# A change to a kernel

A Trainium2 kernel in raw Bass. Each change is traced through the code before it is run; then its result is given, and at the end why.

## The inputs

From the reference program:

~~~python
kernel_name = 'mk_conv_preact_d4_conv_nhwc32_r2_df3bb2'
~~~

The reference program's inputs, by name, type and shape:

~~~text
x: float32 [32, 32, 32, 32]
L0_conv_weight: float32 [1, 32, 32, 32, 32, 9]
L0_conv_bias_p: float32 [1, 32, 32, 32]
L0_conv_gamma: float32 [32]
L0_conv_beta: float32 [32]
L1_conv_weights: float32 [32, 32, 32, 32, 3, 3]
L2_conv_weight: float32 [1, 32, 32, 32, 32, 9]
L2_conv_bias_p: float32 [1, 32, 32, 32]
L2_conv_gamma: float32 [32]
L2_conv_beta: float32 [32]
L3_conv_weight: float32 [32, 32, 560, 32]
L3_conv_idx_a: int32 [496]
L3_conv_idx_b: int32 [496]
~~~

## The kernel

This version passes the check below. Parts that the changes do not touch are left out, as marked.

~~~python
from contextlib import ExitStack
import concourse.bass as bass
from concourse import mybir
F32 = mybir.dt.float32
F16 = mybir.dt.float16
BF16 = mybir.dt.bfloat16
I32 = mybir.dt.int32
ALU = mybir.AluOpType
ACT = mybir.ActivationFunctionType
X = mybir.AxisListType.X
P = 128
B = C = H = W = 32
G = 4
V = 32 // G
U = 32
ROW = V * B
STATE = U * ROW
TAPS = 3
# ... lines 19 to 28 stand in the diff
GN_EPS = 1e-5
BN_EPS = 1e-5
HALF_SCALE = 1024.0
PAIRS = W * (W - 1) // 2
FEATS = 2 * W + PAIRS
FT = 5
FP = FEATS // FT
C4 = 4
NK = V * C // C4
POS = G * C4
FCOL = POS * B
W3CHUNK = FT * POS * W
def build(nc, x, w_conv, bias, gamma_beta, w_mix, mats, sel_rows, sel_index, is_linear, out):
    ctx = ExitStack()
    with ctx:
        def sb(name, shape, dt):
            return ctx.enter_context(nc.sbuf_tensor(name, shape, dt))
        def sem(name):
            return ctx.enter_context(nc.semaphore(name))
        def sems(name, n):
            return [sem(f"{name}{i}") for i in range(n)]
        state_a = sb("state_a", [P, STATE], F32)
        state_b = sb("state_b", [P, STATE], F32)
# ... lines 52 to 58 stand in the diff
        wring = sb("wring", [P, RING, CHUNK], F32)
        signs = sb("signs", [P, 2, CHUNK], F16)
        bias_sb = [sb(f"bias{m}", [P, U * V], F32) for m in range(2)]
# ... lines 62 to 76 stand in the diff
        linear = sb("linear", [FP, FT], F32)
        parts = work[0:KC, :].bitcast(BF16).rearrange("p (g n) -> p g n", g=G)
        feats = [state_b[0:FP, n * FT * FCOL:(n + 1) * FT * FCOL].rearrange("p (t n) -> p t n", t=FT) for n in range(2)]
        xn = [state_b[:, i * 1024:(i + 1) * 1024] for i in range(V)]
        thirds = signs[:, :, :].bitcast(BF16).rearrange("p s (k n) -> p s k n", k=3)
        left = state_b[0:FP, 7168:7168 + 2 * FCOL].rearrange("p (s n) -> p s n", s=2)
# ... lines 83 to 90 stand in the diff
        w_in = sems("w_in", RING)
        signs_made = sem("signs_made")
        abs_made = sem("abs_made")
        conv_done = sem("conv_done")
        bank_free = sem("bank_free")
        window_in = sems("window_in", 2)
# ... lines 97 to 102 stand in the diff
        norm_made = sems("norm_made", 3)
# ... lines 104 to 113 stand in the diff
        relu_total = sems("relu_total", 2)
        inverse = sem("inverse")
        root = sem("root")
        dve_chain = sem("dve_chain")
        act_chain = sem("act_chain")
        transposed = sem("transposed")
        t_hi = sem("t_hi")
        t_rest = sem("t_rest")
        t_mid = sem("t_mid")
        t_lo = sem("t_lo")
        parts_out = sems("parts_out", 2)
        parts_in = sem("parts_in")
        gathered = sem("gathered")
        left_made = sem("left_made")
        feats_made = sem("feats_made")
        mixed = sem("mixed")
        result_made = sem("result_made")
        out_sem = sem("out_sem")
        block = ctx.enter_context(nc.Block())
        states = [(state_a, state_b), (state_a, state_b), (state_b, state_a)]
        def rows(t, c):
            return t[:, c * CU * ROW:(c + 1) * CU * ROW]
        @block.sync
        def _(sp):
            def load_weights(layer, u, slot):
                if layer < 3:
                    sp.dma_start(wring[0:KC, slot, :], w_conv[layer][u]).then_inc(w_in[slot], 16)
# ... lines 141 to 155 stand in the diff
            zi = zeros.bitcast(I32)
            for edge in (0, PAD - 1):
                sp.dma_start(image[:, edge, :, :].rearrange("c v b -> c (v b)"), zi).then_inc(border_in, 16)
                sp.dma_start(image[:, 1:PAD - 1, edge, :],
                             zi[:, 0:U * B].rearrange("c (u b) -> c u b", u=U)).then_inc(border_in, 16)
            sp.wait_ge(border_in, 64)
            for layer in range(3):
# ... lines 163 to 181 stand in the diff
                    else:
                        sp.wait_ge(signs_made, U * (layer // 2) + u + 1)
                        sp.wait_ge(abs_made, U * (layer // 2) + u + 1)
                with sp.Fori(0, U // RING - 1) as it:
                    for s in range(RING):
                        slot_used(it * RING + s)
                        load_weights(layer, it * RING + s + RING, s)
                        if s % 2:
                            sp.wait_ge(conv_done, it * RING + (U * layer + s + 1))
# ... lines 191 to 194 left out
            def load_mix(k, slot):
                sp.wait_ge(mixed, k + (1 - RING))
                load_weights(3, k, slot)
            for i in range(V):
                n = i % 2
                sp.wait_ge(t_lo, i + 1)
                sp.dma_start(parts_dram[:, :, :, i, :].rearrange("g w k n -> (g w) k n"),
                             thirds[:, n, :, :]).then_inc(parts_out[n], 16)
                sp.wait_ge(parts_out[n], 16 * (i // 2 + 1))
                for k in range(3):
                    sp.dma_start(parts[k * W:(k + 1) * W, :, i * C * B:(i + 1) * C * B],
                                 parts_dram[:, :, k, i, :].rearrange("g w n -> w g n")).then_inc(parts_in, 16)
            with sp.Fori(1, NK // RING) as it:
                for s in range(RING):
                    load_mix(it * RING + s, s)
# ... lines 210 to 216 stand in the diff
                pool.dma_start(dst, src).then_inc(consts_in, 16)
            with pool.Fori(0, NK // 4) as it:
# ... lines 219 to 225 stand in the diff
            def link(ins):
                chain[0] += 1
                ins.then_inc(act_chain, 1)
            def square(layer):
# ... lines 230 to 275 stand in the diff
                act.activation(norm[:, i * 1024:(i + 1) * 1024], state_a[:, i * 1024:(i + 1) * 1024],
                               ACT.Square).then_inc(squares[3], 1)
            take_root(rstd[:, 0:B], tmp_a[:, 0:B], 6)
            for i in range(V):
                n = i % 2
                act.wait_ge(xn_made[3], i + 1)
                if i >= 2:
                    act.wait_ge(parts_out[n], 16 * (i // 2))
                act.activation(thirds[:, n, 0, :], xn[i], ACT.Copy).then_inc(t_hi, 1)
                act.wait_ge(t_rest, i + 1)
                act.activation(thirds[:, n, 1, :], xn[i], ACT.Copy).then_inc(t_mid, 1)
            with act.Fori(0, NK // 2) as it:
                for g in range(2 * FT):
                    act.wait_ge(gathered, it * (2 * FT) + g + 1)
                    act.activation(left[:, g % 2, :], psum[0:FP, 2 + g % 2, :], ACT.Copy).then_inc(left_made, 1)
        @block.vector
        def _(dve):
            chain = [0]
            def link(ins):
                chain[0] += 1
                ins.then_inc(dve_chain, 1)
                dve.wait_ge(dve_chain, chain[0])
            def inverse_root(out, var, tmp, eps, nth):
                link(dve.tensor_scalar(var, var, eps, None, ALU.add))
                dve.reciprocal(tmp, var).then_inc(inverse, 1)
                dve.wait_ge(root, nth)
                link(dve.tensor_tensor(tmp, out, out, ALU.mult))
                link(dve.tensor_tensor(tmp, tmp, var, ALU.mult))
# ... lines 304 to 313 stand in the diff
                return t.rearrange("p (u k b) -> p u b k", u=U // 2, b=B)
            for layer in range(3):
# ... lines 316 to 369 stand in the diff
                        with dve.Fori(0, V // RING) as half:
                            for s in range(RING):
                                dve.wait_ge(conv_done, half * RING + (U * layer + wg * V + s + 1))
                                for g in range(G):
                                    res = scratch[g * C:(g + 1) * C, bass.ds((half * RING + (wg * V + s)) * ROW, ROW)]
# ... lines 375 to 424 stand in the diff
                dve.tensor_reduce(sc[:, 13:14], relu_sums[:, :], X, ALU.add).then_inc(relu_red[m], 1)
                dve.wait_ge(relu_total[m], 1)
                link(dve.tensor_scalar(sc[:, 14:15], psum[:, 4, 24:25], 1.0 / (BN_COUNT * C), None, ALU.mult))
                for c in range(NCHUNK):
                    dve.scalar_tensor_tensor(rows(st, c), rows(scratch, c), sc[:, 14:15], rows(st, c),
                                             ALU.mult, ALU.add).then_inc(state_done[layer], 1)
            dve.wait_ge(state_done[2], NCHUNK)
            old = state_b[:, :].rearrange("p (w i b) -> p i b w", w=W, b=B)
            for i in range(V):
# ... lines 434 to 447 stand in the diff
            m_op, r_op = (t.unsqueeze(1).to_broadcast([P, C, B]) for t in (mn, rs))
            for i in range(V + 2):
                if i < V:
                    t = xn[i].rearrange("p (c b) -> p c b", b=B)
                    link(dve.tensor_tensor(t, state_a[:, i * 1024:(i + 1) * 1024].rearrange("p (c b) -> p c b", b=B),
                                           m_op, ALU.subtract))
                    dve.tensor_tensor(t, t, r_op, ALU.mult).then_inc(xn_made[3], 1)
                if 1 <= i <= V:
                    dve.wait_ge(xn_made[3], i)
                    dve.wait_ge(t_hi, i)
                    dve.tensor_tensor(xn[i - 1], xn[i - 1], thirds[:, (i - 1) % 2, 0, :], ALU.subtract).then_inc(t_rest, 1)
                if i >= 2:
                    dve.wait_ge(t_rest, i - 1)
                    dve.wait_ge(t_mid, i - 1)
                    dve.tensor_tensor(thirds[:, i % 2, 2, :], xn[i - 2], thirds[:, i % 2, 1, :],
                                      ALU.subtract).then_inc(t_lo, 1)
            def products(k, n):
                for t in range(FT):
                    dve.wait_ge(left_made, k * FT + (t + 1))
                    dve.scalar_tensor_tensor(feats[n][:, t, :], psum[0:FP, 4 + (n * FT + t) % 2, :], linear[:, t:t + 1],
                                             left[:, (n * FT + t) % 2, :], ALU.add, ALU.mult).then_inc(feats_made, 1)
# ... lines 469 to 475 stand in the diff
                add_result(it * 2, 0)
                products(it * 2 + 2, 0)
                add_result(it * 2 + 1, 1)
            products(NK - 1, 1)
            add_result(NK - 2, 0)
# ... lines 481 to 523 stand in the diff
                    continue
# ... lines 525 to 540 stand in the diff
                for side in range(2):
                    last = pe.matmul(psum[0:FP, 2 + 2 * side + bank, :], sel[:, side, t * FP:(t + 1) * FP], cols,
                                     start=True, stop=True)
# ... lines 544 to 556 stand in the diff
                n = s % 2
                pe.wait_ge(w_in[s], fill)
                for t in range(FT):
                    if ahead:
                        pe.wait_ge(feats_made, k * FT + (FT + t - 1))
# ... lines 562 to 574 left out
def _rearranged(np, inputs):
    x = inputs["x"]
    xs = x.reshape(B, C, H, G, V).transpose(3, 1, 2, 4, 0).reshape(P, STATE)
# ... lines 578 to 584 stand in the diff
    b2 = inputs["L2_conv_bias_p"].reshape(C, G, V, W).transpose(1, 0, 3, 2).reshape(P, U * V)
    gb = np.stack([np.tile(inputs[n], G) for n in
                   ("L0_conv_gamma", "L0_conv_beta", "L2_conv_gamma", "L2_conv_beta")], axis=1)
    w3 = inputs["L3_conv_weight"].reshape(C // C4, C4, G, V, FT, FP, W)
    w3 = w3.transpose(3, 0, 5, 4, 1, 2, 6).reshape(NK, FP, W3CHUNK)
    p = np.arange(P)
    mats = np.stack([p[:, None] // C == p // C, np.ones((P, P), bool), p[:, None] % C == p % C,
# ... lines 592 to 615 left out
~~~

## The check

Each version is built for the chip and then run in the instruction-level simulator with its race detector on. The run must end, and the outputs must be finite and agree with the reference within bounds. A version can fail by a data race, a semaphore race, a deadlock, NaN or inf, wrong values, a read of memory that it has not written, or a refusal by the build. The simulator fills memory that was never written with NaN and refuses most reads of bytes that still belong to an earlier tile.

## Change 1, to the kernel above

~~~diff
--- before.py
+++ after.py
@@ -19,10 +19,10 @@
 KC = TAPS * C
 CHUNK = V * G * TAPS * C
 PAD = U + 2
-SLOTS = V + 2
 UC = 2
 RING = 4
-NCHUNK = 4
+ACT_ABS = 512
+NCHUNK = 8
 CU = U // NCHUNK
 GN_COUNT = C * H * 2
 BN_COUNT = B * H * W
@@ -52,7 +52,7 @@
         work = sb("work", [P, 2 * STATE], F32)
         norm = work[:, 0:STATE]
         norm16 = norm.bitcast(F16)
-        WIN = G * UC * SLOTS * B
+        WIN = UC * PAD * B
         window = [work[0:KC, STATE + n * WIN:STATE + (n + 1) * WIN] for n in range(2)]
         zeros = work[0:C, STATE:STATE + PAD * B]
         sel_i = work[0:KC, 0:2 * FEATS].bitcast(I32).rearrange("p (s n) -> p s n", s=2)
@@ -62,15 +62,17 @@
         gb_sb = sb("gb_sb", [P, 4], F32)
         mats_sb = sb("mats_sb", [P, 4, P], F32)
         in_quadrant, everywhere, same_channel, same_pair = (mats_sb[:, n, :] for n in range(4))
-        red = sb("red", [P, 2, 512], F32)
-        mean = sb("mean", [P, 512], F32)
-        rstd = sb("rstd", [P, 512], F32)
-        tmp_a = sb("tmp_a", [P, 512], F32)
-        tmp_b = sb("tmp_b", [P, 512], F32)
-        abs_sums = sb("abs_sums", [P, U], F32)
+        stats = sb("stats", [P, 6, 512], F32)
+        red = stats[:, 0:2, :]
+        mean, rstd, tmp_a, tmp_b = (stats[:, n, :] for n in range(2, 6))
+        u_sums = stats[:, 0:2, :].rearrange("p s n -> p (s n)")
+        u_squares = stats[:, 2:4, :].rearrange("p s n -> p (s n)")
+        u_squared = [tmp_a[:, 0:ROW], tmp_b[:, 0:ROW]]
+        abs_sums = sb("abs_sums", [P, 2 * U], F32)
+        row_sums = sb("row_sums", [P, U * V], F32)
+        square_sums = sb("square_sums", [P, U], F32)
         abs_sum = sb("abs_sum", [P, 1], F32)
-        sc = sb("sc", [P, 16], F32)
-        bst = sb("bst", [P, STATE // 512, 6], F32)
+        sc = sb("sc", [P, 32], F32)
         relu_sums = sb("relu_sums", [P, NCHUNK], F32)
         sel = sb("sel", [KC, 2, FEATS], BF16)
         row_id = sb("row_id", [KC, 1], F32)
@@ -83,8 +85,9 @@
         psum = ctx.enter_context(nc.psum_tensor("psum", [P, 8, 512], F32))
         image = nc.dram_tensor("image", (C, PAD, PAD, B), I32, kind="Internal").ap()
         parts_dram = nc.dram_tensor("parts_dram", (G, W, 3, V, C * B), BF16, kind="Internal").ap()
-        x_in = sem("x_in")
+        x_in = sems("x_in", NCHUNK)
         consts_in = sem("consts_in")
+        mats_in = sem("mats_in")
         zeros_set = sem("zeros_set")
         border_in = sem("border_in")
         sel_made = sem("sel_made")
@@ -97,6 +100,8 @@
         image_in = [sems(f"image_in{l}_", NCHUNK) for l in range(3)]
         squares = sems("squares", 4)
         gn_red = sems("gn_red", 4)
+        gn_acc = sems("gn_acc", 4)
+        gn_acc_read = sems("gn_acc_read", 4)
         gn_sums = sems("gn_sums", 4)
         xn_made = sems("xn_made", 4)
         hi_made = sems("hi_made", 3)
@@ -104,10 +109,12 @@
         state_done = sems("state_done", 4)
         abs_red = sems("abs_red", 2)
         abs_total = sems("abs_total", 2)
-        bn_mean_in = sems("bn_mean_in", 2)
-        bn_mean = sems("bn_mean", 2)
-        bn_var_in = sems("bn_var_in", 2)
-        bn_var = sems("bn_var", 2)
+        rows_summed = sem("rows_summed")
+        rows_squared = sem("rows_squared")
+        u_row_squared = sem("u_row_squared")
+        u_row_summed = sem("u_row_summed")
+        bn_sums_in = sems("bn_sums_in", 2)
+        bn_sums = sems("bn_sums", 2)
         bn_affine = sems("bn_affine", 2)
         relu_made = sems("relu_made", 2)
         relu_red = sems("relu_red", 2)
@@ -141,15 +148,13 @@
                 else:
                     sp.dma_start(wring[0:FP, slot, 0:W3CHUNK], w_mix[u]).then_inc(w_in[slot], 16)
             def load_window(n, u):
-                dst = window[n].bitcast(I32).rearrange("p (g u n) -> p g u n", g=G, u=UC)
                 for tap in range(TAPS):
-                    src = image[:, bass.ds(u + tap, UC), :, :]
-                    for g in range(G):
-                        sp.dma_start(dst[tap * C:(tap + 1) * C, g, :, :],
-                                     src[:, :, g * V:g * V + SLOTS, :].rearrange("c u s b -> c u (s b)")
-                                     ).then_inc(window_in[n], 16)
+                    sp.dma_start(window[n][tap * C:(tap + 1) * C, :].bitcast(I32),
+                                 image[:, bass.ds(u + tap, UC), :, :].rearrange("c u v b -> c (u v b)")
+                                 ).then_inc(window_in[n], 16)
             for c in range(NCHUNK):
-                sp.dma_start(rows(state_a, c), rows(x, c)).then_inc(x_in, 16)
+                sp.dma_start(rows(state_a, c), rows(x, c)).then_inc(x_in[c], 16)
+            sp.dma_start(mats_sb[:, :, :], mats).then_inc(mats_in, 16)
             for s in range(RING):
                 load_weights(0, s, s)
             sp.wait_ge(zeros_set, 1)
@@ -163,19 +168,21 @@
                 ni = norm.bitcast(I32).rearrange("p (u n) -> p u n", u=U)
                 if layer:
                     for n in range(2):
-                        sp.wait_ge(window_in[n], 16 * TAPS * G * 8 * layer)
+                        sp.wait_ge(window_in[n], 16 * TAPS * 8 * layer)
+                    sp.wait_ge(conv_done, U * layer)
                 for c in range(NCHUNK):
                     sp.wait_ge(norm_made[layer], c + 1)
                     for g in range(G):
                         sp.dma_start(image[:, 1 + c * CU:1 + (c + 1) * CU, 1 + g * V:1 + (g + 1) * V, :]
                                      .rearrange("c u v b -> c u (v b)"),
                                      ni[g * C:(g + 1) * C, c * CU:(c + 1) * CU, :]).then_inc(image_in[layer][c], 16)
-                for c in range(NCHUNK):
+                    if c == 1:
+                        for d in range(2):
+                            sp.wait_ge(image_in[layer][d], 16 * G)
+                        load_window(0, 0)
+                        load_window(1, UC)
+                for c in range(2, NCHUNK):
                     sp.wait_ge(image_in[layer][c], 16 * G)
-                if layer:
-                    sp.wait_ge(conv_done, U * layer)
-                load_window(0, 0)
-                load_window(1, UC)
                 def slot_used(u):
                     if layer == 1:
                         sp.wait_ge(conv_done, U * layer + u + 1)
@@ -210,7 +217,7 @@
         @block.gpsimd
         def _(pool):
             pool.memset(zeros, 0.0).then_inc(zeros_set, 1)
-            for n, (dst, src) in enumerate([(mats_sb[:, :, :], mats), (gb_sb[:, :], gamma_beta),
+            for n, (dst, src) in enumerate([(gb_sb[:, :], gamma_beta),
                                             (bias_sb[0][:, :], bias[0]), (bias_sb[1][:, :], bias[1]),
                                             (sel_i, sel_index), (row_id[:, :], sel_rows),
                                             (linear[:, :], is_linear)]):
@@ -219,7 +226,7 @@
                 pool.wait_ge(result_made, it * 4 + 4)
                 pool.dma_start(out[:, bass.ds(it * 512, 512)], state_a[:, bass.ds(it * 512, 512)]).then_inc(out_sem, 16)
             pool.wait_ge(out_sem, 16 * (NK // 4))
-        CONSTS = 16 * 7
+        CONSTS = 16 * 6
         @block.scalar
         def _(act):
             chain = [0]
@@ -230,46 +237,61 @@
                 st, scratch = states[layer]
                 for c in range(NCHUNK):
                     if layer == 0:
-                        act.wait_ge(x_in, 64)
+                        act.wait_ge(x_in[c], 16)
                     else:
-                        act.wait_ge(*(state_done[0], c + 1) if layer == 1 else (bank_free, RING + 2 * U))
+                        act.wait_ge(state_done[0], c + 1)
                     act.activation(rows(scratch, c), rows(st, c), ACT.Square).then_inc(squares[layer], 1)
             def take_root(out, inv, nth):
                 act.wait_ge(inverse, nth)
                 act.activation(out, inv, ACT.Sqrt).then_inc(root, 1)
             for layer in range(3):
                 st, scratch = states[layer]
-                square(layer)
+                if layer < 2:
+                    square(layer)
                 n_stat = ROW if layer < 2 else 512
                 take_root(rstd[:, 0:n_stat], tmp_a[:, 0:n_stat], 2 * layer + 1 - layer // 2)
                 if layer == 1:
+                    with act.Fori(0, U // 2) as it:
+                        for s in range(2):
+                            act.wait_ge(bank_free, it * 2 + (RING + U * layer + s + 1))
+                            act.wait_ge(u_row_summed, it * 2 + s)
+                            act.activation(u_squared[s], scratch[:, bass.ds((it * 2 + s) * ROW, ROW)],
+                                           ACT.Square).then_inc(u_row_squared, 1)
                     continue
                 m = layer // 2
                 hi = norm16.rearrange("p (u v k b) -> p u v k b", u=U, v=V, k=2)[:, :, :, 0, :]
                 t = scratch[:, :].rearrange("p (u v b) -> p u v b", u=U, v=V)
                 for c in range(NCHUNK):
                     act.wait_ge(xn_made[layer], c + 1)
-                    for h in range(2):
-                        us = slice(c * CU + h * CU // 2, c * CU + (h + 1) * CU // 2)
-                        act.activation(hi[:, us], t[:, us], ACT.Copy).then_inc(hi_made[layer], 1)
-                for u in range(2):
+                    us = slice(c * CU, (c + 1) * CU)
+                    act.activation(hi[:, us], t[:, us], ACT.Copy).then_inc(hi_made[layer], 1)
+                def take_signs(u, col, s):
+                    act.activation(tmp_a[0:KC, 0:ACT_ABS], wring[0:KC, s, CHUNK - ACT_ABS:CHUNK], ACT.Abs,
+                                   accum_out=abs_sums[0:KC, col])
+                    act.activation(signs[0:KC, s % 2, :], wring[0:KC, s, :], ACT.Sign).then_inc(signs_made, 1)
+                def square_row(u, col):
+                    act.wait_ge(bank_free, u + (RING + U * layer + 1))
+                    act.activation(tmp_b[:, 0:ROW], scratch[:, bass.ds(u * ROW, ROW)], ACT.Square,
+                                   accum_out=square_sums[:, col]).then_inc(rows_squared, 1)
+                for u in range(RING):
                     act.wait_ge(w_in[u], 16 * (8 * layer + 1))
-                    if m:
-                        act.wait_ge(conv_done, U * layer)
-                    act.activation(signs[0:KC, u, :], wring[0:KC, u, :], ACT.Sign).then_inc(signs_made, 1)
-                for u in range(2, RING):
-                    act.wait_ge(w_in[u], 16 * (8 * layer + 1))
-                    act.wait_ge(conv_done, U * layer + u - 1)
-                    act.activation(signs[0:KC, u % 2, :], wring[0:KC, u, :], ACT.Sign).then_inc(signs_made, 1)
+                    if u >= 2 or m:
+                        act.wait_ge(conv_done, U * layer + max(u - 1, 0))
+                    take_signs(u, slice(U + u, U + u + 1), u)
+                    if u >= 2:
+                        square_row(u - 2, slice(u - 2, u - 1))
                 with act.Fori(1, U // RING) as it:
                     for s in range(RING):
                         act.wait_ge(w_in[s], it * 16 + 16 * (8 * layer + 1))
                         act.wait_ge(conv_done, it * RING + (U * layer + s - 1))
-                        act.activation(signs[0:KC, s % 2, :], wring[0:KC, s, :], ACT.Sign).then_inc(signs_made, 1)
+                        take_signs(it * RING + s, bass.ds(it * RING + (U + s), 1), s)
+                        square_row(it * RING + (s - 2), bass.ds(it * RING + (s - 2), 1))
+                for u in range(U - 2, U):
+                    square_row(u, slice(u, u + 1))
                 take_root(sc[:, 11:12], sc[:, 15:16], 2 + 3 * m)
-                act.wait_ge(bn_affine[m], 2)
                 for c in range(NCHUNK):
-                    act.activation(rows(scratch, c), rows(scratch, c), ACT.Relu, scale=sc[:, 4:5], bias=sc[:, 5:6],
+                    act.wait_ge(bn_affine[m], c + 1)
+                    act.activation(rows(scratch, c), rows(scratch, c), ACT.Relu,
                                    accum_out=relu_sums[:, c:c + 1]).then_inc(relu_made[m], 1)
             for i in range(V):
                 act.wait_ge(transposed, i + 1)
@@ -304,10 +326,6 @@
                 link(dve.tensor_scalar(tmp, tmp, -0.5, 1.5, ALU.mult, ALU.add))
                 link(dve.tensor_tensor(out, out, tmp, ALU.mult))
             dve.memset(sc[:, :], 0.0).then_inc(bank_free, RING)
-            dve.wait_ge(consts_in, CONSTS)
-            for side in range(2):
-                dve.tensor_scalar(sel[:, side, :], sel_i[:, side, :], row_id[:, 0:1], None,
-                                  ALU.is_equal).then_inc(sel_made, 1)
             def pairs_of_v(t):
                 return t.rearrange("p (u r) -> p r u", r=ROW)
             def pairs_of_u(t):
@@ -316,54 +334,48 @@
                 st, scratch = states[layer]
                 by_v = layer < 2
                 n_stat = ROW if by_v else 512
-                def reduce(side, t):
-                    if by_v:
-                        dve.tensor_reduce(red[:, side, 0:ROW], pairs_of_v(t), X, ALU.add).then_inc(gn_red[layer], 1)
-                    else:
-                        dve.tensor_reduce(red[:, side, :].rearrange("p (u b) -> p u b", b=B), pairs_of_u(t), X,
-                                          ALU.add).then_inc(gn_red[layer], 1)
-                if layer == 0:
-                    dve.wait_ge(x_in, 64)
-                elif layer == 1:
-                    dve.wait_ge(state_done[0], NCHUNK)
-                else:
-                    dve.wait_ge(bank_free, RING + 2 * U)
-                reduce(0, st[:, :])
-                dve.wait_ge(squares[layer], NCHUNK)
-                reduce(1, scratch[:, :])
+                mn, rs, ta, tb = (t[:, 0:n_stat] for t in (mean, rstd, tmp_a, tmp_b))
+                if by_v:
+                    dve.wait_ge(squares[layer], NCHUNK)
+                    dve.tensor_reduce(red[:, 1, 0:ROW], pairs_of_v(scratch[:, :]), X, ALU.add).then_inc(gn_red[layer], 1)
+                    dve.wait_ge(gn_acc[layer], 1)
+                    dve.tensor_copy(red[:, 0, 0:ROW], psum[:, 4, 0:ROW]).then_inc(gn_red[layer], 1)
                 dve.wait_ge(gn_sums[layer], 1)
-                sums = psum[:, 4, 0:n_stat]
-                sums2 = psum[:, 5, 0:n_stat]
-                mn, rs, ta, tb = (t[:, 0:n_stat] for t in (mean, rstd, tmp_a, tmp_b))
-                link(dve.tensor_scalar(mn, sums, 1.0 / GN_COUNT, None, ALU.mult))
+                sums = psum[:, 5, 0:n_stat]
+                sums2 = psum[:, 6, 0:n_stat]
+                link(dve.tensor_scalar(mn, sums, 1.0 / GN_COUNT / (C if by_v else 1), None, ALU.mult))
                 link(dve.tensor_tensor(ta, mn, mn, ALU.mult))
                 link(dve.scalar_tensor_tensor(tb, sums2, 1.0 / GN_COUNT, ta, ALU.mult, ALU.subtract))
                 inverse_root(rs, tb, ta, GN_EPS, 2 * layer + 1 - layer // 2)
                 if layer != 1:
                     link(dve.tensor_scalar(rs, rs, HALF_SCALE, None, ALU.mult))
                 dst = norm if layer == 1 else scratch
-                for c in range(NCHUNK):
-                    if by_v:
-                        view = [rows(t, c).rearrange("p (u r) -> p u r", r=ROW) for t in (st, dst)]
-                        m_op, r_op = (t.unsqueeze(1).to_broadcast([P, CU, ROW]) for t in (mn, rs))
-                    else:
-                        view = [rows(t, c).rearrange("p (u k b) -> p u k b", u=CU // 2, b=B) for t in (st, dst)]
-                        m_op, r_op = (t[:, c * CU // 2 * B:(c + 1) * CU // 2 * B].rearrange("p (u b) -> p u b", b=B)
-                                      .unsqueeze(2).to_broadcast([P, CU // 2, 2 * V, B]) for t in (mn, rs))
-                    link(dve.tensor_tensor(view[1], view[0], m_op, ALU.subtract))
-                    dve.tensor_tensor(view[1], view[1], r_op, ALU.mult).then_inc(
-                        norm_made[1] if layer == 1 else xn_made[layer], 1)
-                if layer != 1:
-                    halves = norm16.rearrange("p (u v k b) -> p u v k b", u=U, v=V, k=2)
-                    t = scratch[:, :].rearrange("p (u v b) -> p u v b", u=U, v=V)
-                    for c in range(NCHUNK):
-                        dve.wait_ge(xn_made[layer], c + 1)
-                        dve.wait_ge(hi_made[layer], 2 * (c + 1))
-                        for h in range(2):
-                            us = slice(c * CU + h * CU // 2, c * CU + (h + 1) * CU // 2)
-                            last = dve.tensor_tensor(halves[:, us, :, 1, :], t[:, us], halves[:, us, :, 0, :],
-                                                     ALU.subtract)
-                        last.then_inc(norm_made[layer], 1)
+                halves = norm16.rearrange("p (u v k b) -> p u v k b", u=U, v=V, k=2)
+                t4 = scratch[:, :].rearrange("p (u v b) -> p u v b", u=U, v=V)
+                for c in range(NCHUNK + 1):
+                    if c < NCHUNK:
+                        if by_v:
+                            view = [rows(t, c).rearrange("p (u r) -> p u r", r=ROW) for t in (st, dst)]
+                            m_op, r_op = (t.unsqueeze(1).to_broadcast([P, CU, ROW]) for t in (mn, rs))
+                        else:
+                            view = [rows(t, c).rearrange("p (u k b) -> p u k b", u=CU // 2, b=B) for t in (st, dst)]
+                            m_op, r_op = (t[:, c * CU // 2 * B:(c + 1) * CU // 2 * B]
+                                          .rearrange("p (u b) -> p u b", b=B)
+                                          .unsqueeze(2).to_broadcast([P, CU // 2, 2 * V, B]) for t in (mn, rs))
+                        link(dve.tensor_tensor(view[1], view[0], m_op, ALU.subtract))
+                        dve.tensor_tensor(view[1], view[1], r_op, ALU.mult).then_inc(
+                            norm_made[1] if layer == 1 else xn_made[layer], 1)
+                    if c and layer != 1:
+                        us = slice((c - 1) * CU, c * CU)
+                        dve.wait_ge(xn_made[layer], c)
+                        dve.wait_ge(hi_made[layer], c)
+                        dve.tensor_tensor(halves[:, us, :, 1, :], t4[:, us], halves[:, us, :, 0, :],
+                                          ALU.subtract).then_inc(norm_made[layer], 1)
+                if layer == 0:
+                    dve.wait_ge(consts_in, CONSTS)
+                    for side in range(2):
+                        dve.tensor_scalar(sel[:, side, :], sel_i[:, side, :], row_id[:, 0:1], None,
+                                          ALU.is_equal).then_inc(sel_made, 1)
                 if layer == 1:
                     src = st[:, :].rearrange("p (h v b) -> p h v b", h=H, b=B)
                     for wg in range(G):
@@ -375,50 +387,72 @@
                                     old = src[wg * C:(wg + 1) * C, g * V:(g + 1) * V, bass.ds(half * RING + s, 1), :]
                                     last = dve.tensor_tensor(
                                         res.rearrange("p (v b) -> p v b", b=B),
-                                        psum[g * C:(g + 1) * C, s, 0:ROW].rearrange("p (v b) -> p v b", b=B),
+                                        psum[g * C:(g + 1) * C, s % 2 * 2:s % 2 * 2 + 2, :].rearrange(
+                                            "p k (v g b) -> p (k v) g b", g=G, b=B)[:, :, g, :],
                                         old.rearrange("p v o b -> p v (o b)"), ALU.add)
                                 last.then_inc(bank_free, 1)
+                                u = half * RING + (wg * V + s)
+                                res = scratch[:, bass.ds(u * ROW, ROW)].rearrange("p (v b) -> p b v", b=B)
+                                dve.wait_ge(bank_free, half * RING + (RING + U * layer + wg * V + s + 1))
+                                dve.tensor_reduce(u_sums[:, bass.ds(u * B, B)], res, X, ALU.add)
+                                dve.wait_ge(u_row_squared, half * RING + (wg * V + s + 1))
+                                dve.tensor_reduce(u_squares[:, bass.ds(u * B, B)],
+                                                  u_squared[s % 2].rearrange("p (v b) -> p b v", b=B),
+                                                  X, ALU.add).then_inc(u_row_summed, 1)
                     continue
                 m = layer // 2
+                bias_sq = tmp_b[:, ROW:2 * ROW]
+                dve.wait_ge(consts_in, CONSTS)
+                link(dve.tensor_tensor(bias_sq, bias_sb[m][:, :], bias_sb[m][:, :], ALU.mult))
+                link(dve.tensor_reduce(sc[:, 16:17], bias_sb[m][:, :], X, ALU.add))
+                link(dve.tensor_reduce(sc[:, 17:18], bias_sq, X, ALU.add))
                 with dve.Fori(0, U // RING) as it:
                     for s in range(RING):
+                        u = it * RING + s
                         dve.wait_ge(w_in[s], it * 16 + 16 * (8 * layer + 1))
-                        dve.tensor_reduce(abs_sums[0:KC, bass.ds(it * RING + s, 1)], wring[0:KC, s, :], X, ALU.add,
+                        dve.tensor_reduce(abs_sums[0:KC, bass.ds(u, 1)], wring[0:KC, s, 0:CHUNK - ACT_ABS], X, ALU.add,
                                           apply_absolute_value=True).then_inc(abs_made, 1)
                         dve.wait_ge(conv_done, it * RING + (U * layer + s + 1))
                         dve.tensor_reduce(
-                            scratch[:, bass.ds((it * RING + s) * ROW, ROW)].rearrange("p (v b) -> p v b", b=B),
+                            scratch[:, bass.ds(u * ROW, ROW)].rearrange("p (v b) -> p v b", b=B),
                             psum[:, s, :].rearrange("p (v k b) -> p v b k", k=2, b=B), X, ALU.add
                         ).then_inc(bank_free, 1)
+                        dve.wait_ge(bank_free, it * RING + (RING + U * layer + s + 1))
+                        dve.tensor_reduce(row_sums[:, bass.ds(u * V, V)],
+                                          scratch[:, bass.ds(u * ROW, ROW)].rearrange("p (v b) -> p v b", b=B),
+                                          X, ALU.add).then_inc(rows_summed, 1)
                 dve.wait_ge(abs_made, U * (m + 1))
+                dve.wait_ge(signs_made, U * (m + 1))
                 dve.tensor_reduce(abs_sum[0:KC, :], abs_sums[0:KC, :], X, ALU.add).then_inc(abs_red[m], 1)
+                dve.wait_ge(rows_summed, U * (m + 1))
+                link(dve.tensor_tensor(bias_sq, row_sums[:, :], bias_sb[m][:, :], ALU.mult))
+                link(dve.tensor_reduce(sc[:, 18:19], bias_sq, X, ALU.add))
+                link(dve.tensor_reduce(sc[:, 19:20], row_sums[:, :], X, ALU.add))
+                dve.wait_ge(rows_squared, U * (m + 1))
+                link(dve.tensor_reduce(sc[:, 20:21], square_sums[:, :], X, ALU.add))
+                link(dve.tensor_scalar(sc[:, 21:22], sc[:, 18:19], 2.0, None, ALU.mult))
+                link(dve.tensor_scalar(sc[:, 22:24], sc[:, 16:18], float(B), None, ALU.mult))
                 dve.wait_ge(abs_total[m], 1)
                 link(dve.tensor_scalar(sc[:, 0:1], psum[:, 4, 0:1], 1.0 / (KC * U * CHUNK) / HALF_SCALE, None, ALU.mult))
-                dve.wait_ge(bank_free, RING + U * (layer + 1))
+                link(dve.scalar_tensor_tensor(sc[:, 2:3], sc[:, 19:20], sc[:, 0:1], sc[:, 22:23], ALU.mult, ALU.add))
+                link(dve.scalar_tensor_tensor(sc[:, 24:25], sc[:, 20:21], sc[:, 0:1], sc[:, 21:22], ALU.mult, ALU.add))
+                dve.scalar_tensor_tensor(sc[:, 3:4], sc[:, 24:25], sc[:, 0:1], sc[:, 23:24], ALU.mult,
+                                         ALU.add).then_inc(bn_sums_in[m], 1)
+                dve.wait_ge(bn_sums[m], 1)
+                link(dve.tensor_scalar(sc[:, 6:8], psum[:, 4, 8:10], 1.0 / BN_COUNT, None, ALU.mult))
+                link(dve.tensor_tensor(sc[:, 8:9], sc[:, 6:7], sc[:, 6:7], ALU.mult))
+                link(dve.tensor_tensor(sc[:, 10:11], sc[:, 7:8], sc[:, 8:9], ALU.subtract))
+                inverse_root(sc[:, 11:12], sc[:, 10:11], sc[:, 15:16], BN_EPS, 2 + 3 * m)
+                link(dve.tensor_tensor(sc[:, 4:5], sc[:, 11:12], gb_sb[:, 2 * m:2 * m + 1], ALU.mult))
+                link(dve.tensor_tensor(sc[:, 12:13], sc[:, 4:5], sc[:, 6:7], ALU.mult))
+                link(dve.tensor_tensor(sc[:, 5:6], gb_sb[:, 2 * m + 1:2 * m + 2], sc[:, 12:13], ALU.subtract))
+                link(dve.tensor_tensor(sc[:, 25:26], sc[:, 4:5], sc[:, 0:1], ALU.mult))
+                offset = tmp_b[:, 0:ROW]
+                link(dve.tensor_scalar(offset, bias_sb[m][:, :], sc[:, 4:5], sc[:, 5:6], ALU.mult, ALU.add))
                 for c in range(NCHUNK):
                     y = rows(scratch, c).rearrange("p (r b) -> p r b", b=B)
-                    bs = bias_sb[m][:, c * CU * V:(c + 1) * CU * V].unsqueeze(2).to_broadcast([P, CU * V, B])
-                    link(dve.scalar_tensor_tensor(y, y, sc[:, 0:1], bs, ALU.mult, ALU.add))
-                    n = CU * ROW // 512
-                    for q in range(n):
-                        last = dve.bn_stats(bst[:, c * n + q, :], scratch[:, (c * n + q) * 512:(c * n + q + 1) * 512])
-                        if c == NCHUNK - 1 and q == n - 1:
-                            link(last)
-                dve.bn_aggr(sc[:, 2:4], bst[:, :, :].rearrange("p n s -> p (n s)")).then_inc(bn_mean_in[m], 1)
-                dve.wait_ge(bn_mean_in[m], 1)
-                dve.wait_ge(bn_mean[m], 1)
-                link(dve.tensor_scalar(sc[:, 6:7], psum[:, 4, 8:9], 1.0 / G, None, ALU.mult))
-                link(dve.tensor_tensor(sc[:, 7:8], sc[:, 2:3], sc[:, 6:7], ALU.subtract))
-                link(dve.tensor_tensor(sc[:, 8:9], sc[:, 7:8], sc[:, 7:8], ALU.mult))
-                dve.tensor_tensor(sc[:, 9:10], sc[:, 8:9], sc[:, 3:4], ALU.add).then_inc(bn_var_in[m], 1)
-                dve.wait_ge(bn_var[m], 1)
-                link(dve.tensor_scalar(sc[:, 10:11], psum[:, 4, 16:17], 1.0 / G, None, ALU.mult))
-                inverse_root(sc[:, 11:12], sc[:, 10:11], sc[:, 15:16], BN_EPS, 2 + 3 * m)
-                dve.tensor_tensor(sc[:, 4:5], sc[:, 11:12], gb_sb[:, 2 * m:2 * m + 1], ALU.mult).then_inc(bn_affine[m], 1)
-                dve.wait_ge(bn_affine[m], 1)
-                link(dve.tensor_tensor(sc[:, 12:13], sc[:, 4:5], sc[:, 6:7], ALU.mult))
-                dve.tensor_tensor(sc[:, 5:6], gb_sb[:, 2 * m + 1:2 * m + 2], sc[:, 12:13],
-                                  ALU.subtract).then_inc(bn_affine[m], 1)
+                    off = offset[:, c * CU * V:(c + 1) * CU * V].unsqueeze(2).to_broadcast([P, CU * V, B])
+                    dve.scalar_tensor_tensor(y, y, sc[:, 25:26], off, ALU.mult, ALU.add).then_inc(bn_affine[m], 1)
                 for c in range(NCHUNK):
                     dve.wait_ge(relu_made[m], c + 1)
                     link(dve.tensor_scalar(rows(scratch, c), rows(scratch, c), 0.0, None, ALU.is_gt))
@@ -434,14 +468,14 @@
                 dve.transpose(state_a[:, i * 1024:(i + 1) * 1024].rearrange("p (c b) -> p b c", b=B),
                               old[:, i]).then_inc(transposed, 1)
             dve.wait_ge(transposed, V)
-            dve.tensor_reduce(red[:, 0, 0:B], state_a[:, :].rearrange("p (r b) -> p b r", b=B), X,
-                              ALU.add).then_inc(gn_red[3], 1)
             dve.wait_ge(squares[3], V)
             dve.tensor_reduce(red[:, 1, 0:B], norm.rearrange("p (r b) -> p b r", b=B), X,
                               ALU.add).then_inc(gn_red[3], 1)
+            dve.wait_ge(gn_acc[3], 1)
+            link(dve.tensor_reduce(red[:, 0, 0:B], psum[:, 4, :].rearrange("p (c b) -> p b c", b=B), X, ALU.add))
             dve.wait_ge(gn_sums[3], 1)
             mn, rs, ta, tb = (t[:, 0:B] for t in (mean, rstd, tmp_a, tmp_b))
-            link(dve.tensor_scalar(mn, psum[:, 4, 0:B], 1.0 / GN_COUNT, None, ALU.mult))
+            link(dve.tensor_scalar(mn, red[:, 0, 0:B], 1.0 / GN_COUNT, None, ALU.mult))
             link(dve.tensor_tensor(ta, mn, mn, ALU.mult))
             link(dve.scalar_tensor_tensor(tb, psum[:, 5, 0:B], 1.0 / GN_COUNT, ta, ALU.mult, ALU.subtract))
             inverse_root(rs, tb, ta, GN_EPS, 6)
@@ -469,7 +503,12 @@
             def add_result(k, n):
                 dve.wait_ge(mixed, k + 1)
                 res = state_a[:, bass.ds(k * 128, 128)]
-                dve.tensor_tensor(res, psum[:, 6 + n, 0:C4 * B], res, ALU.add).then_inc(result_made, 1)
+                for g in range(G):
+                    q = slice(g * C, (g + 1) * C)
+                    out_g = res[q, :].rearrange("p (c b) -> p c b", b=B)
+                    last = dve.tensor_tensor(
+                        out_g, psum[q, 6 + n, :].rearrange("p (c g b) -> p c g b", g=G, b=B)[:, :, g, :], out_g, ALU.add)
+                last.then_inc(result_made, 1)
             products(0, 0)
             with dve.Fori(0, NK // 2 - 1) as it:
                 products(it * 2 + 1, 1)
@@ -481,43 +520,68 @@
             add_result(NK - 1, 1)
         @block.tensor
         def _(pe):
-            pe.wait_ge(consts_in, CONSTS)
-            pe.wait_ge(sel_made, 2)
+            pe.wait_ge(mats_in, 16)
             for layer in range(3):
                 st, scratch = states[layer]
                 by_v = layer < 2
-                pe.wait_ge(gn_red[layer], 2)
+                if by_v:
+                    for u in range(U):
+                        if u % CU == 0:
+                            if layer:
+                                pe.wait_ge(state_done[0], u // CU + 1)
+                            else:
+                                pe.wait_ge(x_in[u // CU], 16)
+                        last = pe.matmul(psum[:, 4, 0:ROW], in_quadrant, st[:, u * ROW:(u + 1) * ROW],
+                                         start=(u == 0), stop=(u == U - 1))
+                    last.then_inc(gn_acc[layer], 1)
+                    pe.wait_ge(gn_red[layer], 2)
+                else:
+                    pe.wait_ge(u_row_summed, U)
                 for side in range(2):
-                    if by_v:
-                        for t in range(2):
+                    for t in range(2):
+                        if by_v:
                             r = red[:, side, 0:ROW].rearrange("p (q t b) -> p q t b", t=2, b=B)[:, :, t:t + 1, :]
-                            last = pe.matmul(psum[:, 4 + side, 0:ROW], in_quadrant,
+                            last = pe.matmul(psum[:, 5 + side, 0:ROW], in_quadrant,
                                              r.to_broadcast([P, V // 2, 2, B]), start=(t == 0), stop=(t == 1))
-                    else:
-                        last = pe.matmul(psum[:, 4 + side, :], everywhere, red[:, side, :], start=True, stop=True)
+                        else:
+                            r = (u_sums, u_squares)[side].rearrange("p (u t b) -> p u t b", t=2, b=B)[:, :, t, :]
+                            last = pe.matmul(psum[:, 5 + side, :], everywhere, r, start=(t == 0), stop=(t == 1))
                 last.then_inc(gn_sums[layer], 1)
                 binary = layer != 1
                 cols = 2 * B if binary else B
                 with pe.Fori(0, U // RING) as it:
                     for s in range(RING):
                         if s % UC == 0:
-                            pe.wait_ge(window_in[s // UC], it * (16 * TAPS * G) + 16 * TAPS * G * (8 * layer + 1))
+                            pe.wait_ge(window_in[s // UC], it * (16 * TAPS) + 16 * TAPS * (8 * layer + 1))
                         if binary:
                             pe.wait_ge(signs_made, it * RING + (U * (layer // 2) + s + 1))
                             wt = signs[0:KC, s % 2, :]
                         else:
                             pe.wait_ge(w_in[s], it * 16 + 16 * (8 * layer + 1))
                             wt = wring[0:KC, s, :]
-                        wt = wt.rearrange("p (v g t o) -> p v g t o", v=V, g=G, t=TAPS)
                         win = window[s // UC].bitcast(F16) if binary else window[s // UC]
-                        win = win.rearrange("p (g u s n) -> p g u s n", g=G, u=UC, s=SLOTS)
-                        pe.wait_ge(bank_free, it * RING + (U * layer + s + 1))
-                        for v in range(V):
-                            for t in range(TAPS):
-                                for g in range(G):
-                                    last = pe.matmul(psum[g * C:(g + 1) * C, s, v * cols:(v + 1) * cols],
-                                                     wt[:, v, g, t, :], win[:, g, s % UC, v + t, :],
-                                                     start=(v == 0 and t == 0), stop=(v == V - 1 and t == TAPS - 1),
+                        win = win.rearrange("p (u v n) -> p u v n", u=UC, v=PAD)[:, s % UC, :, :]
+                        if binary:
+                            wt = wt.rearrange("p (v g t o) -> p v g t o", v=V, g=G, t=TAPS)
+                            pe.wait_ge(bank_free, it * RING + (U * layer + s + 1))
+                            for v in range(V):
+                                for t in range(TAPS):
+                                    for g in range(G):
+                                        last = pe.matmul(psum[g * C:(g + 1) * C, s, v * cols:(v + 1) * cols],
+                                                         wt[:, v, g, t, :], win[:, g * V + v + t, :],
+                                                         start=(v == 0 and t == 0), stop=(v == V - 1 and t == TAPS - 1),
+                                                         skip_group_check=True)
+                        else:
+                            wt = wt.rearrange("p (v t m) -> p v t m", v=V, t=TAPS)
+                            pe.wait_ge(bank_free, it * RING + (RING + U * layer + s - 1))
+                            for v in range(V):
+                                for t in range(TAPS):
+                                    bank = s % 2 * 2 + v // (V // 2)
+                                    col = v % (V // 2) * G * cols
+                                    last = pe.matmul(psum[:, bank, col:col + G * cols], wt[:, v, t, :],
+                                                     win[:, v + t:v + t + (G - 1) * V + 1:V, :],
+                                                     start=(v % (V // 2) == 0 and t == 0),
+                                                     stop=(v % (V // 2) == V // 2 - 1 and t == TAPS - 1),
                                                      skip_group_check=True)
                         last.then_inc(conv_done, 1)
                 if not binary:
@@ -525,16 +589,19 @@
                 m = layer // 2
                 pe.wait_ge(abs_red[m], 1)
                 pe.matmul(psum[:, 4, 0:1], everywhere[0:KC, :], abs_sum[0:KC, :], start=True, stop=True).then_inc(abs_total[m], 1)
-                pe.wait_ge(bn_mean_in[m], 1)
-                pe.matmul(psum[:, 4, 8:9], same_channel, sc[:, 2:3], start=True, stop=True).then_inc(bn_mean[m], 1)
-                pe.wait_ge(bn_var_in[m], 1)
-                pe.matmul(psum[:, 4, 16:17], same_channel, sc[:, 9:10], start=True, stop=True).then_inc(bn_var[m], 1)
+                pe.wait_ge(bn_sums_in[m], 1)
+                pe.matmul(psum[:, 4, 8:10], same_channel, sc[:, 2:4], start=True, stop=True).then_inc(bn_sums[m], 1)
                 pe.wait_ge(relu_red[m], 1)
                 pe.matmul(psum[:, 4, 24:25], everywhere, sc[:, 13:14], start=True, stop=True).then_inc(relu_total[m], 1)
-            pe.wait_ge(gn_red[3], 2)
-            for side in range(2):
-                last = pe.matmul(psum[:, 4 + side, 0:B], same_pair, red[:, side, 0:B], start=True, stop=True)
-            last.then_inc(gn_sums[3], 1)
+            for i in range(V):
+                pe.wait_ge(transposed, i + 1)
+                for h in range(2):
+                    last = pe.matmul(psum[:, 4, :], same_pair, state_a[:, (2 * i + h) * 512:(2 * i + h + 1) * 512],
+                                     start=(i == 0 and h == 0), stop=(i == V - 1 and h == 1))
+            last.then_inc(gn_acc[3], 1)
+            pe.wait_ge(gn_red[3], 1)
+            pe.matmul(psum[:, 5, 0:B], same_pair, red[:, 1, 0:B], start=True, stop=True).then_inc(gn_sums[3], 1)
+            pe.wait_ge(sel_made, 2)
             def gather(k, n, t):
                 cols = parts[:, :, bass.ds(k * (C4 * B), C4 * B)]
                 bank = (n * FT + t) % 2
@@ -544,13 +611,12 @@
                 last.then_inc(gathered, 1)
             def mix(k, n, slot, t):
                 pe.wait_ge(feats_made, k * FT + (t + 1))
-                wt = wring[0:FP, slot, 0:W3CHUNK].rearrange("p (t c g o) -> p t c g o", t=FT, c=C4, g=G)
+                wt = wring[0:FP, slot, 0:W3CHUNK].rearrange("p (t c m) -> p t c m", t=FT, c=C4)
+                f = feats[n][:, t, :].rearrange("p (g c b) -> p c g b", g=G, c=C4)
                 for c in range(C4):
-                    for g in range(G):
-                        last = pe.matmul(psum[g * C:(g + 1) * C, 6 + n, c * B:(c + 1) * B], wt[:, t, c, g, :],
-                                         feats[n][:, t, (g * C4 + c) * B:(g * C4 + c + 1) * B],
-                                         start=(t == 0 and c == 0), stop=(t == FT - 1 and c == C4 - 1),
-                                         skip_group_check=True)
+                    last = pe.matmul(psum[:, 6 + n, c * G * B:(c + 1) * G * B], wt[:, t, c, :], f[:, c, :, :],
+                                     start=(t == 0 and c == 0), stop=(t == FT - 1 and c == C4 - 1),
+                                     skip_group_check=True)
                 if t == FT - 1:
                     last.then_inc(mixed, 1)
             def step(k, s, fill, ahead=True):
@@ -578,7 +644,7 @@
     w0 = inputs["L0_conv_weight"].reshape(C, C, H, G, V, TAPS, TAPS)
     w0 = w0.transpose(2, 5, 1, 4, 3, 6, 0).reshape(U, KC, CHUNK)
     w1 = inputs["L1_conv_weights"].reshape(G, V, W, C, C, TAPS, TAPS)
-    w1 = w1.transpose(2, 5, 4, 1, 0, 6, 3).reshape(U, KC, CHUNK)
+    w1 = w1.transpose(2, 5, 4, 1, 6, 0, 3).reshape(U, KC, CHUNK)
     w2 = inputs["L2_conv_weight"].reshape(C, C, G, V, W, TAPS, TAPS)
     w2 = w2.transpose(4, 6, 1, 3, 2, 5, 0).reshape(U, KC, CHUNK)
     b0 = inputs["L0_conv_bias_p"].reshape(C, H, G, V).transpose(2, 0, 1, 3).reshape(P, U * V)
~~~

### Trace

1. Diff by hunk.
- Constants: SLOTS is dropped, ACT_ABS=512, NCHUNK 4→8, so CU=4.
- WIN becomes 2·34·32=2176. The hunk's context keeps `norm = work[:, 0:STATE]` and `sel_i = work[0:KC, 0:2 * FEATS]`.
- SBUF: `stats` replaces red/mean/rstd/tmp; adds row_sums and square_sums; `bst` goes.
- Semaphores: x_in per chunk; new mats_in, gn_acc, rows_*, u_row_*, bn_sums.
- SP: mats is loaded by SP, one window DMA per tap, windows loaded after chunk 1.
- Pool: six constant loads, CONSTS=96.
- ACT: abs of 512 columns, square rows, layer 1 squares, Relu without affine.
- DVE: the sel build moves behind layer 0's normalise loop; new statistics and batch norm sums.
- PE: waits only mats_in at the start; accumulates sums in bank 4; layer 1 conv uses bank pairs; mix is 128 wide; sel_made is waited for at the end.
- Host: w1 transpose.

2. Space, since the allocations are large.
- state_a+state_b+work = 131072 bytes per partition; wring 4·3072·4=49152; signs 12288; bias 2048; gb 16; mats 2048.
- stats 12288; abs_sums 256; row_sums 1024; square_sums 128; abs_sum 4; sc 128; relu_sums 32; sel 2·560·2=2240; row_id 4; linear 20.
- The sum is 212748. With small tensors padded to 32 bytes it is 212832. The Trainium skill's SBUF page gives about 208 KiB usable, 212992. It fits.

3. Layer 1 convolution. Does trip u overwrite a bank pair still being read?
- PE waits `bank_free, it * RING + (RING + U * layer + s - 1)`, so u=2 waits for 37. The memset gives 4, layer 0 gives 32, and u=0's evacuation gives the 37th. Trip 2 uses banks 0,1, last used by trip 0.
- u=0 waits 35 and u=1 waits 36; layer 0's banks 0,1 end with u=29 (count 34) and banks 2,3 with u=31 (count 36). At u=31 the wait is 66, which u=29 supplies.
- Shapes: wt is [96,128], win is 4 slots of 32 = 128 columns, col runs 0..384. Each bank gets one start at v%4==0, t=0, clearing its bits once per group. DVE picks the diagonal block g, 8×32. The w1 transpose (2,5,4,1,6,0,3) gives (v, t, g, o), which matches `(v t m)`.

4. Layer 1 squares: is u_squared[s] overwritten before it is reduced?
- ACT waits `u_row_summed, it * 2 + s`: trip 0 needs 0, trip 2 needs 2, trip 31 needs 31. Slot u-2 has been reduced by then. DVE waits for u_row_squared u+1. No cycle: ACT also waits for bank_free of the same u, which DVE increments before it waits.
- u_sums and u_squares overlie red, mean and rstd; their readers in layer 1 are earlier DVE work, or PE matmuls closed by gn_sums. The layer 2 matmuls wait `u_row_summed, U`.

5. Windows loaded early. After chunks 0 and 1 the image holds rows 1..8. load_window(0,0) reads rows 0..3 and load_window(1,2) reads rows 2..5; both chunks' image_in are waited for to 16·G. Reuse across layers is held by `conv_done, U * layer`, moved ahead of the image writes. The later chunks are waited for before the ring loop.

6. Sel construction. The removed block was `dve.wait_ge(consts_in, CONSTS)` and two tensor_scalar reads of sel_i, ahead of all layers; PE also lost its consts_in and sel_made waits at the start. Who holds sel_i's bytes in between?
- FEATS=64+496=560, so sel_i covers columns 0..1119 of work on partitions 0..95. norm covers columns 0..8191 of the same tensor, and `norm16 = norm.bitcast(F16)` the same bytes. They overlap in all of chunk 0 (columns 0..1023) and 96 columns of chunk 1.
- Pool starts `(sel_i, sel_index)` as the fourth of six DMAs; the only signal is consts_in.
- In layer 0 ACT runs `act.activation(hi[:, us], t[:, us], ACT.Copy)` for c=0 after `xn_made[layer], c + 1`. DVE then writes `halves[:, us, :, 1, :]` for c=0. Both write norm columns 0..1023.
- Only after all nine trips of that loop does DVE execute `dve.wait_ge(consts_in, CONSTS)` and read sel_i.

7. Could an indirect edge order the Pool DMA before ACT's write?
- xn_made comes from DVE. Ahead of it DVE waits for squares[0], gn_acc[0], gn_sums[0] and root. Squares need x_in[c]; gn_acc and gn_sums come from PE, which waited for mats_in and x_in; root comes from ACT.
- None includes consts_in. SP's mats_in is a different DMA, and the Trainium skill's DMA page says nothing orders DMAs across engines except a completion wait. Pool's zeros_set precedes its DMAs and says nothing about their landing.
- So the sel_index write and ACT's norm write are unordered, as are DVE's lo write and the SP DMAs reading norm into image. The finding is a write-write and write-read race on work.

8. Suppose the DMA lands early. ACT and DVE then replace every sel_i word with fp16 halves before `ALU.is_equal` reads it, so sel would be wrong and gather would select nothing useful. If it lands late, the normalised image is corrupted instead. No landing time gives a right result for both.

9. Remaining places.
- square_row uses tmp_b[:,0:256] and bias_sq tmp_b[:,256:512], disjoint; `offset` reuses the first half after `rows_squared, U * (m + 1)`.
- ACT's abs scratch tmp_a is written after xn_made, when DVE's inverse_root has finished with it.
- Layer 2 abs columns: DVE fills 0..31 and ACT 32..63; `signs_made` covers the latter before the reduction.
- ReLU: ACT waits `bn_affine[m], c + 1`, matching DVE's eight increments.
- Final normalisation: bank 4 accumulates 16 matmuls, and DVE reads it after gn_acc[3].

10. Weighing. The statistics and bank-pair rewrites count out. The moved sel build removes the only edge protecting sel_i inside norm. The missing order exists on every schedule and is met in layer 0, far ahead of the final wrong values it would also cause. The expected first report is a data race between the sel_index DMA and the writes of norm.

Verdict before the run: it fails with a data race (chance of passing: 4 in 100).

### Result

The version failed with a data race.

~~~text
RaceCondition: Single-core race (core 0)
WRITE(work) without proper synchronization with prior op WRITE(work) that updates consts_in to 64, but this WRITE only waited on consts_in >= 0. The prior op is SDMA packets on SWDGE queue 0 (qPoolDynamic) engines 0,1,2,3,4,5,6,7,8,9,10,11,12,13,14,15 (#3 on engine 0).
Prior Instruction I-617 :  PL DMACopy out=[dt.int32@work_set:[[16384, 96], [1, 1120]]] in=[dt.int32@in_index_set:[[1120, 96], [1, 1120]]] queue=qPoolDynamic mode=Copy oob_is_err=True cce_op=AluOpType.bypass single_packet=False ant_dge_precooked=False  update:S[consts_in]+=16
Current Instruction I-661 : ACT Activation wait:S[xn_made0]>=1 out=[dt.float16@work_set:[[32768, 128], [64, 32], [1, 32]]] in=[dt.float32@state_b_set:[[8192, 128], [1, 1024]], 0, 1, 0] func=ActivationFunctionType.Copy  update:S[hi_made0]++1
~~~

## Why change 1 failed

Another version passed the same check. Against the failing version:

~~~diff
--- before.py
+++ after.py
@@ -54,8 +54,9 @@
         norm16 = norm.bitcast(F16)
         WIN = UC * PAD * B
         window = [work[0:KC, STATE + n * WIN:STATE + (n + 1) * WIN] for n in range(2)]
-        zeros = work[0:C, STATE:STATE + PAD * B]
-        sel_i = work[0:KC, 0:2 * FEATS].bitcast(I32).rearrange("p (s n) -> p s n", s=2)
+        SPARE = STATE + 2 * WIN
+        zeros = work[0:C, SPARE:SPARE + PAD * B]
+        sel_i = work[0:KC, SPARE + PAD * B:SPARE + PAD * B + 2 * FEATS].bitcast(I32).rearrange("p (s n) -> p s n", s=2)
         wring = sb("wring", [P, RING, CHUNK], F32)
         signs = sb("signs", [P, 2, CHUNK], F16)
         bias_sb = [sb(f"bias{m}", [P, U * V], F32) for m in range(2)]
@@ -101,7 +102,6 @@
         squares = sems("squares", 4)
         gn_red = sems("gn_red", 4)
         gn_acc = sems("gn_acc", 4)
-        gn_acc_read = sems("gn_acc_read", 4)
         gn_sums = sems("gn_sums", 4)
         xn_made = sems("xn_made", 4)
         hi_made = sems("hi_made", 3)
@@ -266,10 +266,14 @@
                     us = slice(c * CU, (c + 1) * CU)
                     act.activation(hi[:, us], t[:, us], ACT.Copy).then_inc(hi_made[layer], 1)
                 def take_signs(u, col, s):
+                    if m or s or not isinstance(u, int):
+                        act.wait_ge(signs_made, u + U * m)
                     act.activation(tmp_a[0:KC, 0:ACT_ABS], wring[0:KC, s, CHUNK - ACT_ABS:CHUNK], ACT.Abs,
                                    accum_out=abs_sums[0:KC, col])
                     act.activation(signs[0:KC, s % 2, :], wring[0:KC, s, :], ACT.Sign).then_inc(signs_made, 1)
                 def square_row(u, col):
+                    if m or not isinstance(u, int) or u:
+                        act.wait_ge(rows_squared, u + U * m)
                     act.wait_ge(bank_free, u + (RING + U * layer + 1))
                     act.activation(tmp_b[:, 0:ROW], scratch[:, bass.ds(u * ROW, ROW)], ACT.Square,
                                    accum_out=square_sums[:, col]).then_inc(rows_squared, 1)
~~~

`sel_i` is a view of columns 0 to 1119 of `work` on partitions 0 to 95, and `norm` is columns 0 to 8191 of the same tensor. Pool's fourth constant DMA fills `sel_i`, so it takes `consts_in` to 4·16 = 64: I-617, 96 partitions by 1120 words. I-661 is ACT's first `act.activation(hi[:, us], t[:, us], ACT.Copy)`, writing fp16 into the first 1024 words of each `work` row. It waits only for `xn_made[0]` at 1, and nothing before that increment waits for `consts_in`.

In the passing kernel the same overlap was protected: DVE ran `dve.wait_ge(consts_in, CONSTS)` and built `sel` before layer 0, and PE waited for `consts_in` and `sel_made`. The change moved the first below the normalise loop and removed the PE waits from the start.

The repair puts `sel_i` behind the windows: `SPARE` = 12544, `zeros` ends at 13632 and `sel_i` at 14752, inside the 16384 columns and outside `norm`. That cures the reported race. The waits it adds in ACT, on `signs_made` and `rows_squared`, are a separate matter: they order ACT's repeated writes of `tmp_a` and `tmp_b`.

The rule, from the DMA skill page, is that only a full completion count shows that data has landed. A chip is harmed too: if the load lands first, as is likely, ACT and DVE overwrite the indices before `ALU.is_equal` reads them (not run).

The trace in hindsight. The forecast was right. Step 6 decided it: `sel_i` lies inside `norm` and the only signal is `consts_in`. Step 7 closed the indirect routes, and the message confirms the pair of writes.
False in step 8: "No landing time gives a right result for both." A landing after SP has copied chunks 0 and 1 of `norm` to `image` serves both, because DVE still waits for `consts_in` before it reads `sel_i`, and layer 0 writes those columns once.
False in step 10: "removes the only edge protecting sel_i inside norm". PE's own waits on `consts_in` and `sel_made`, ahead of `gn_sums`, gave a second route; the change removed those as well.
Passed over in step 9, and so too quick in step 10's "The statistics and bank-pair rewrites count out": ACT writes the scratch outputs `tmp_a` and `tmp_b` again in each trip without a wait on its own write of the trip before. The passing version adds such waits; the message shown does not reach that point, so whether the check needs them is not shown.
The build's success settles the space sum of step 2.

To carry over. When a wait and the read it guards move later in a kernel, list every view that shares bytes with the DMA's destination and is written between the old place and the new, and check that each such write is still ordered behind the DMA's completion count and behind the moved read.
